# A change to a kernel

A Trainium2 kernel in raw Bass. Each change is traced through the code before it is run; then its result is given, and at the end why.

## The inputs

From the reference program:

~~~python
kernel_name = 'mk_xattn_ffn_d1_seqx_r8_d59c8d'
~~~

The reference program's inputs, by name, type and shape:

~~~text
x: float32 [64, 64, 256]
ctx_1024: float32 [64, 64, 128]
fside_BxSx2_0: float32 [64, 64, 2]
L0_xattn_Wq: float32 [256, 256]
L0_xattn_Wkv: float32 [128, 512]
L0_xattn_Wout: float32 [256, 256]
L0_xattn_bout: float32 [256]
L0_ffn_Wg: float32 [8, 256]
L0_ffn_W1: float32 [8, 176, 256]
L0_ffn_W2: float32 [8, 176, 256]
L0_ffn_W3: float32 [8, 256, 176]
~~~

## The kernel

This version passes the check below. Parts that the changes do not touch are left out, as marked.

~~~python
import math
from contextlib import ExitStack
import numpy as np
import concourse.bass as bass
from concourse import mybir
P = 128
ALU = mybir.AluOpType
ACT = mybir.ActivationFunctionType
F32 = mybir.dt.float32
BF16 = mybir.dt.bfloat16
I32 = mybir.dt.int32
U32 = mybir.dt.uint32
AX_X = mybir.AxisListType.X
MAGIC = 1.5 * 2.0 ** 23
EPS = 1e-5
class Turn:
    def __init__(self, i, c, u=2):
        self.i, self.c, self.u = i, c, u
    def plus(self, d):
        return Turn(self.i, self.c + d, self.u)
    def times(self, m, d=0):
        return self.i * (self.u * m) + (self.c * m + d)
    @property
    def n(self):
        return self.times(1)
    def slot(self, ring):
        return self.c % ring
    def round(self, ring):
        return self.i * (self.u // ring) + self.c // ring
    @property
    def par(self):
        return self.slot(2)
    @property
    def half(self):
        return self.round(2)
    def within(self, end):
        return not isinstance(self.i, int) or 0 <= self.n < end
def xattn_ffn_kernel(nc, x, ctx_in, pos, Wq, Wkv, Wout, bout, Wg, W1, W2, W3, out):
    B, N, D = x.shape
    CD = ctx_in.shape[2]
    E, H, _ = W1.shape
    TOKENS = B * N
    T = TOKENS // P
    KC = D // P
    HEADS, HD = 32, 8
    GH = 8
    G = HEADS // GH
    GW = GH * HD
    SCALE = float(np.float32(1.0) / np.sqrt(np.float32(HD)))
    HA = 96
    HB = H - HA
    OVER = HA - HB
    RC = TOKENS + P
    NBLK = 2 * TOKENS // P + E - 1
    SPARE = E - 1
    RW = D + 1
    NOWHERE = 1 << 20
    assert N == 64 and P == 2 * N and T % 2 == 0 and NBLK % 4 == 3 and CD == P and D == 2 * P
    x_rows = x.rearrange("b n d -> (b n) d")
# ... lines 60 to 62 left out
    routed = nc.dram_tensor("routed_rows", (E * RC + SPARE * P, RW), F32, kind="Internal").ap()
    results = nc.dram_tensor("result_rows", (2 * TOKENS, D), F32, kind="Internal").ap()
    with ExitStack() as es:
        def sb(name, shape, dt=F32):
            return es.enter_context(nc.sbuf_tensor(name, shape, dt))
        def sem(name):
            return es.enter_context(nc.semaphore(name))
        banks = [es.enter_context(nc.psum_tensor(f"bank{n}", [P, 512], F32)) for n in range(8)]
        ps_l, ps_pt, ps_qk, ps_vo, ps_nd, ps_tr = banks[0:2], banks[2:4], banks[4], banks[5], banks[6], banks[7]
        xres = sb("xres", [P, T, D])
        ctx_sb = sb("ctx_sb", [P, 2, CD])
        xn = sb("xn", [P, 2, D])
        stats = sb("stats", [P, 2, 6])
        mv1 = sb("mv1", [P, 2, 2])
        rstd1 = sb("rstd1", [P, 2])
        mv2 = sb("mv2", [P, 2, 2])
        rstd2 = sb("rstd2", [P, 2])
# ... lines 80 to 85 left out
        rot = sb("rot", [P, 512])
        kT = sb("kT", [P, 2, G, N])
        qbd = sb("qbd", [P, 2, G, P])
        km = sb("km", [P, 2, G, GH, N])
        vst = sb("vst", [P, 2, 2 * HEADS // 2, 32])
        rowmax = sb("rowmax", [P, 2, GH])
        shifted = sb("shifted", [P, 2, 512])
# ... lines 93 to 96 left out
        xs = sb("xs", [P, 2, 2, RW])
        x2T = sb("x2T", [P, D])
        top8 = sb("top8", [P, 8])
        idx8 = sb("idx8", [P, 8], U32)
        idxf = sb("idxf", [P, 2])
        onehot = sb("onehot", [P, 2, E])
        chosen = sb("chosen", [P, E], BF16)
        seen = sb("seen", [P, E], BF16)
        place = sb("place", [P, E])
        place2 = sb("place2", [P, 2, E])
        slotf = sb("slotf", [P, 2])
        slots = sb("slots", [P, 2, 2], I32)
        topv = sb("topv", [P, T, 2])
        ident = sb("ident", [P, P])
        tri = sb("tri", [P, P], BF16)
        ones_bf = sb("ones_bf", [P, P], BF16)
# ... lines 113 to 115 left out
        bout_sb = sb("bout_sb", [P, D])
# ... lines 117 to 123 left out
        region = sb("region", [P, E])
# ... lines 125 to 134 left out
        wgT = sb("wgT", [P, KC, E])
# ... lines 136 to 156 left out
        RB = 4
# ... lines 158 to 170 left out
        in_tile = [sem("in_even"), sem("in_odd")]
# ... lines 172 to 179 left out
        stats1_done, mv1_done, rstd1_done, xn_done, xb_done = (
            sem(s) for s in ("stats1_done", "mv1_done", "rstd1_done", "xn_done", "xb_done"))
        eps1_done, eps2_done = sem("eps1_done"), sem("eps2_done")
        xT_done, xT_sb, qk_done, v_done, v_sb = (sem(s) for s in ("xT_done", "xT_sb", "qk_done", "v_done", "v_sb"))
        rope_done, rot_done = sem("rope_done"), sem("rot_done")
        kT_done, kT_sb, qT_done, qT_sb, km_done = (sem(s) for s in ("kT_done", "kT_sb", "qT_done", "qT_sb", "km_done"))
        l_done, max_done, shift_done, exp_done, pt_done, pt_sb, pv_done = (
            sem(s) for s in ("l_done", "max_done", "shift_done", "exp_done", "pt_done", "pt_sb", "pv_done"))
        rden_done, norm_done, out_done, x1_done = (sem(s) for s in ("rden_done", "norm_done", "out_done", "x1_done"))
        stats2_done, mv2_done, rstd2_done, x2n_done = (
            sem(s) for s in ("stats2_done", "mv2_done", "rstd2_done", "x2n_done"))
        x2T_done, x2T_sb, gate_done, top_done, rank_done, rank_read, slot_done = (
            sem(s) for s in ("x2T_done", "x2T_sb", "gate_done", "top_done", "rank_done", "rank_read", "slot_done"))
        route_step = sem("route_step")
        chosen_done = sem("chosen_done")
        scattered = [sem("scattered_even"), sem("scattered_odd")]
# ... lines 196 to 208 left out
        N_POOL_CONST, N_DVE_CONST, N_W = 9, 13, 6
        NWT = E * KC * 2 + E
# ... lines 211 to 234 left out
        def apart(eng):
            eng.sem_inc(waits_over, 1)
        def wait_past(eng, semaphore, value):
            if not (isinstance(value, int) and value <= 0):
                eng.wait_ge(semaphore, value)
        def pipeline(eng, body):
            def do(stage, t, *args):
                if t.within(T):
                    stage(t, *args)
            for c in range(-3, 3):
                body(do, Turn(0, c))
            with eng.Fori(1, (T - 4) // 2) as i:
                body(do, Turn(i, 1))
                body(do, Turn(i, 2))
            for c in range(T - 3, T + 2):
                body(do, Turn(0, c))
        def blocks(eng, body, before, after, prepare=None):
            def do(stage, b):
                if b.within(NBLK):
                    stage(b)
            for c in range(-before, 7):
                body(do, Turn(0, c, 4))
            with eng.Fori(1, (NBLK - 7) // 4) as i:
                if prepare:
                    prepare(i)
                for c in range(3, 7):
                    body(do, Turn(i, c, 4))
            for c in range(NBLK - 4, NBLK + after):
                body(do, Turn(0, c, 4))
        def upto(value):
            return min(value, T) if isinstance(value, int) else value
        @block.sync
        def _(sp):
            def load_tile(t):
                wait_past(sp, xn_done, t.n - 1)
                apart(sp)
                wait_past(sp, xT_done, t.n - 1)
                apart(sp)
                sp.dma_start(xres[:, bass.ds(t.n, 1), :].rearrange("p a d -> p (a d)"),
                             x_rows[bass.ds(t.times(P), P), :]).then_inc(in_tile[t.par], 16)
                sp.dma_start(ctx_sb[:, t.par, :], ctx_rows[bass.ds(t.times(P), P), :]).then_inc(in_tile[t.par], 16)
            load_tile(Turn(0, 0))
            sp.dma_start(wkv_raw[:], Wkv).then_inc(w_in, 16)
# ... lines 278 to 325 left out
        def _(pool):
# ... lines 327 to 355 left out
            def rstd_of_x1(t):
                pool.wait_ge(mv2_done, t.n + 1)
                wait_past(pool, rstd2_done, t.n)
                apart(pool)
                nc.gpsimd.tensor_scalar(var_eps2[:], mv2[:, t.par, 1:2], EPS, None, ALU.add).then_inc(eps2_done, 1)
                pool.wait_ge(eps2_done, t.n + 1)
                wait_past(pool, x2n_done, t.times(3))
                nc.gpsimd.tensor_tensor(rstd2[:, t.par:t.par + 1], var_eps2[:], minus_half[:], ALU.pow)\
                    .then_inc(rstd2_done, 1)
            def add_bias(t):
                pool.wait_ge(w_in, 16 * N_W)
                pool.wait_ge(xn_done, t.n + 1)
                xt = xres[:, bass.ds(t.n, 1), :].rearrange("p a d -> p (a d)")
                nc.gpsimd.tensor_tensor(xt, xt, bout_sb[:], ALU.add).then_inc(xb_done, 1)
            def rotate(t):
                pool.wait_ge(rope_done, t.n + 1)
                wait_past(pool, qT_done, t.n)
                nc.gpsimd.tensor_tensor(rot[:], rope_a[:], rope_b[:], ALU.add).then_inc(rot_done, 1)
            def mask_keys(t):
                pool.wait_ge(kT_sb, t.n + 1)
                wait_past(pool, l_done, t.times(G, -G))
                for g in range(G):
                    nc.gpsimd.tensor_tensor(km[:, t.par, g], kT[:, t.par, g].unsqueeze(1).broadcast_to([P, GH, N]),
                                            mask[:].unsqueeze(2).broadcast_to([P, GH, N]), ALU.mult)\
                        .then_inc(km_done, 1)
            def scatter(t):
                pool.wait_ge(slot_done, t.n + 1)
                apart(pool)
                for k in range(2):
                    nc.gpsimd.indirect_dma_start(
                        routed[:, :], bass.IndirectOffsetOnAxis(ap=slots[:, t.par, k:k + 1], axis=0),
                        xs[:, t.par, k, :], None).then_inc(scattered[t.par], 16)
            pool.wait_ge(dve_const, N_DVE_CONST)
            def body(do, t):
                do(mask_keys, t.plus(1))
                do(scatter, t.plus(-3))
                do(rotate, t.plus(2))
                do(rstd_of_x, t.plus(3))
                do(add_bias, t.plus(2))
                do(rstd_of_x1, t.plus(-1))
            pipeline(pool, body)
            scatter(Turn(0, T - 1))
            def take_dest(b):
                pool.wait_ge(blk_in[b.slot(RB)], b.round(RB) * 16 + 16)
                wait_past(pool, y_out[b.slot(RB)], b.round(RB) * 16)
                apart(pool)
                nc.gpsimd.tensor_copy(blk_dest[:, b.slot(RB):b.slot(RB) + 1], xb[:, b.slot(RB), D:RW])\
                    .then_inc(dest_done, 1)
# ... lines 404 to 414 left out
            def ffn_body(do, b):
                do(take_dest, b)
                do(store_block, b.plus(-2))
            blocks(pool, ffn_body, 0, 2)
        @block.vector
        def _(dve):
            V = nc.vector
            def stats_of_x(t):
                dve.wait_ge(in_tile[t.par], t.half * 32 + 32)
                wait_past(dve, mv1_done, t.n)
                apart(dve)
                V.bn_stats(stats[:, 0, :], xres[:, bass.ds(t.n, 1), :].rearrange("p a d -> p (a d)"))\
                    .then_inc(stats1_done, 1)
                dve.wait_ge(stats1_done, t.n + 1)
                wait_past(dve, xn_done, t.n - 1)
                apart(dve)
                V.bn_aggr(mv1[:, t.par, :], stats[:, 0, :]).then_inc(mv1_done, 1)
            def normalise_x(t):
                dve.wait_ge(rstd1_done, t.n + 1)
                wait_past(dve, xT_done, t.n - 1)
                V.tensor_scalar(xn[:, t.par, :], xres[:, bass.ds(t.n, 1), :].rearrange("p a d -> p (a d)"),
                                mv1[:, t.par, 0:1], rstd1[:, t.par:t.par + 1], ALU.subtract, ALU.mult)\
                    .then_inc(xn_done, 1)
            def rope(t):
                dve.wait_ge(qk_done, t.n + 1)
                wait_past(dve, rot_done, t.n)
                cos = cos_t[:, bass.ds(t.n, 1), :].rearrange("p a c -> p (a c)")
                V.tensor_tensor(rope_a[:].rearrange("p (s c) -> p s c", c=4),
                                ps_qk[:].rearrange("p (s c) -> p s c", c=4),
                                cos.unsqueeze(1).broadcast_to([P, P, 4]), ALU.mult)
                for i in range(2):
                    sn = sin_t[:, bass.ds(t.n, 1), i, :].rearrange("p a c -> p (a c)")
                    o = rope_b[:].rearrange("p (s i h c) -> p s i h c", s=2 * G, i=2, c=4)[:, :, i]
                    q = ps_qk[:].rearrange("p (s i h c) -> p s i h c", s=2 * G, i=2, c=4)[:, :, 1 - i]
                    ins = V.tensor_tensor(o, q, sn.unsqueeze(1).unsqueeze(1).broadcast_to([P, 2 * G, GH, 4]), ALU.mult)
                ins.then_inc(rope_done, 1)
            def shift(t, g):
                l = ps_l[g % 2][:].rearrange("p (h k) -> p h k", k=N)
                dve.wait_ge(l_done, t.times(G, g + 1))
                wait_past(dve, shift_done, t.times(G, g - 1))
                V.tensor_reduce(rowmax[:, g % 2, :], l, AX_X, ALU.max).then_inc(max_done, 1)
                dve.wait_ge(max_done, t.times(G, g + 1))
                wait_past(dve, exp_done, t.times(G, g - 1))
                V.tensor_tensor(shifted[:, g % 2, :].rearrange("p (h k) -> p h k", k=N), l,
                                rowmax[:, g % 2, :].unsqueeze(2).broadcast_to([P, GH, N]), ALU.subtract)\
                    .then_inc(shift_done, 1)
            def normalise_attn(t):
                dve.wait_ge(pv_done, t.times(2, 2))
                wait_past(dve, norm_done, t.n)
                V.reciprocal(rden[:], ps_nd[:, D:2 * D]).then_inc(rden_done, 1)
                dve.wait_ge(rden_done, t.n + 1)
                wait_past(dve, out_done, t.n)
                V.tensor_tensor(attnT[:], ps_nd[:, 0:D], rden[:], ALU.mult).then_inc(norm_done, 1)
            def residual(t):
                xt = xres[:, bass.ds(t.n, 1), :].rearrange("p a d -> p (a d)")
                dve.wait_ge(out_done, t.n + 1)
                dve.wait_ge(xb_done, t.n + 1)
                V.tensor_tensor(xt, ps_vo[:, 0:D], xt, ALU.add).then_inc(x1_done, 1)
                dve.wait_ge(x1_done, t.n + 1)
                wait_past(dve, mv2_done, t.n)
                apart(dve)
                V.bn_stats(stats[:, 1, :], xt).then_inc(stats2_done, 1)
                dve.wait_ge(stats2_done, t.n + 1)
                wait_past(dve, x2n_done, t.times(3))
                apart(dve)
                V.bn_aggr(mv2[:, t.par, :], stats[:, 1, :]).then_inc(mv2_done, 1)
            def normalise_x1(t):
                xt = xres[:, bass.ds(t.n, 1), :].rearrange("p a d -> p (a d)")
                dve.wait_ge(rstd2_done, t.n + 1)
                wait_past(dve, scattered[t.par], t.half * 32)
                wait_past(dve, x2T_done, t.n)
                for k in range(2):
                    V.tensor_scalar(xs[:, t.par, k, 0:D], xt, mv2[:, t.par, 0:1], rstd2[:, t.par:t.par + 1],
                                    ALU.subtract, ALU.mult).then_inc(x2n_done, 1)
                V.tensor_copy(xs[:, t.par, :, D:RW],
                              dest[:, bass.ds(t.n, 1), :].rearrange("p a k -> p (a k)").unsqueeze(2))\
                    .then_inc(x2n_done, 1)
            def choose(t):
                scores = ps_tr[:, 0:E]
                dve.wait_ge(gate_done, t.n + 1)
                wait_past(dve, slot_done, t.n)
                apart(dve)
                V.max(top8[:], scores).then_inc(route_step, 1)
                dve.wait_ge(route_step, t.times(6, 1))
                apart(dve)
                V.max_index(idx8[:], top8[:], scores).then_inc(route_step, 1)
                V.tensor_copy(topv[:, bass.ds(t.n, 1), :].rearrange("p a k -> p (a k)"), top8[:, 0:2])
                dve.wait_ge(route_step, t.times(6, 2))
                V.tensor_copy(idxf[:], idx8[:, 0:2]).then_inc(route_step, 1)
                dve.wait_ge(route_step, t.times(6, 3))
                V.tensor_tensor(onehot[:], iota_e[:].unsqueeze(1).broadcast_to([P, 2, E]),
                                idxf[:].unsqueeze(2).broadcast_to([P, 2, E]), ALU.is_equal).then_inc(route_step, 1)
                dve.wait_ge(route_step, t.times(6, 4))
                wait_past(dve, rank_done, t.n)
                V.tensor_tensor(chosen[:], onehot[:, 0, :], onehot[:, 1, :], ALU.add).then_inc(top_done, 1)
            def allot(t):
                dve.wait_ge(rank_done, t.n + 1)
                wait_past(dve, chosen_done, t.n)
                V.tensor_tensor(place[:], ps_tr[:, E:2 * E], region[:], ALU.add).then_inc(rank_read, 1)
                V.tensor_tensor(seen[:], seen[:], chosen[:], ALU.add).then_inc(chosen_done, 1)
                dve.wait_ge(rank_read, t.n + 1)
                V.tensor_tensor(place2[:], onehot[:], place[:].unsqueeze(1).broadcast_to([P, 2, E]), ALU.mult)\
                    .then_inc(route_step, 1)
                dve.wait_ge(route_step, t.times(6, 5))
                V.tensor_reduce(slotf[:], place2[:], AX_X, ALU.add).then_inc(route_step, 1)
                dve.wait_ge(route_step, t.times(6, 6))
                V.tensor_copy(slots[:, t.par, :], slotf[:]).then_inc(slot_done, 1)
            steps = [0]
            def step(ins):
                steps[0] += 1
                ins.then_inc(dve_step, 1)
                dve.wait_ge(dve_step, steps[0])
# ... lines 527 to 558 left out
            V.tensor_scalar(af, af, 3.1415925, -3.1415925, ALU.min, ALU.max).then_inc(rope_tables, 1)
            dve.wait_ge(rope_tables, 4)
            def body(do, t):
                do(normalise_x1, t.plus(-2))
                do(shift, t, 1)
                do(normalise_attn, t.plus(-1))
                do(shift, t, 2)
                do(stats_of_x, t.plus(3))
                do(rope, t.plus(2))
                do(shift, t, 3)
                do(choose, t.plus(-2))
                do(normalise_x, t.plus(3))
                do(residual, t.plus(-1))
                do(shift, t.plus(1), 0)
                do(allot, t.plus(-2))
            pipeline(dve, body)
            dve.wait_ge(cnt_done, 1)
            tabs = [0]
            def tab(ins):
                tabs[0] += 1
                ins.then_inc(tab_step, 1)
                dve.wait_ge(tab_step, tabs[0])
# ... lines 581 to 619 left out
            def copy_y(b):
                dve.wait_ge(y_done, b.n + 1)
                wait_past(dve, y_out[b.slot(RB)], b.round(RB) * 16)
                V.tensor_copy(y_sb[:, b.slot(RB), :], ps_y[b.par][:, 0:D]).then_inc(y_copied, 1)
# ... lines 624 to 645 left out
        def _(act):
            S = nc.scalar
# ... lines 648 to 658 left out
                                           ps_vo[64 * o:64 * o + 64, D:2 * D].rearrange(
                                               "p (j q d) -> p j q d", q=2, d=HD)[:, :, q], ACT.Copy)
                ins.then_inc(v_sb, 1)
            def copy_kT(t):
                act.wait_ge(kT_done, t.n + 1)
                wait_past(act, km_done, t.times(G, -G))
                for b in range(2):
                    ins = S.activation(kT[64 * b:64 * b + 64, t.par], ps_tr[0:64, :].rearrange(
                        "p (g b k) -> p g b k", g=G, b=2)[:, :, b], ACT.Copy)
                ins.then_inc(kT_sb, 1)
            def copy_qT(t):
                act.wait_ge(qT_done, t.n + 1)
                wait_past(act, l_done, t.times(G, -G))
                for b in range(2):
                    ins = S.activation(qbd[64 * b:64 * b + 64, t.par, :, 64 * b:64 * b + 64], ps_tr[0:64, :].rearrange(
                        "p (g b k) -> p g b k", g=G, b=2)[:, :, b], ACT.Copy)
                ins.then_inc(qT_sb, 1)
            def exponential(t, g):
                act.wait_ge(shift_done, t.times(G, g + 1))
                wait_past(act, pt_done, t.times(G, g - 1))
                S.activation(expd[:, g % 2, :], shifted[:, g % 2, :], ACT.Exp, scale=SCALE).then_inc(exp_done, 1)
            def copy_pT(t, g):
                act.wait_ge(pt_done, t.times(G, g + 1))
                wait_past(act, pv_done, t.times(2, g // 2 - 1))
                S.activation(pT[:, g, :], ps_pt[g % 2][:], ACT.Copy).then_inc(pt_sb, 1)
            def copy_x2T(t):
                act.wait_ge(x2T_done, t.n + 1)
                wait_past(act, gate_done, t.n)
                S.activation(x2T[:], ps_tr[:, 0:D], ACT.Copy).then_inc(x2T_sb, 1)
# ... lines 688 to 695 left out
                .then_inc(wg_sb, 1)
            act.wait_ge(dve_const, N_DVE_CONST)
            def body(do, t):
                do(copy_kT, t.plus(1))
                do(exponential, t, 1)
                do(copy_xT, t.plus(2))
                do(copy_pT, t, 0)
                do(copy_qT, t.plus(1))
                do(exponential, t, 2)
                do(copy_v, t.plus(1))
                do(copy_pT, t, 1)
                do(copy_x2T, t.plus(-2))
                do(exponential, t, 3)
                do(copy_pT, t, 2)
                do(exponential, t.plus(1), 0)
                do(copy_pT, t, 3)
            pipeline(act, body)
            for n in range(0, NWT, 2):
                act.wait_ge(wt_done, n + 1)
# ... lines 715 to 726 left out
            def ffn_body(do, b):
                do(silu, b)
                do(copy_xbT, b.plus(1))
# ... lines 730 to 738 left out
        def _(pe):
            M = nc.tensor
            def transpose_x(t):
                pe.wait_ge(xn_done, t.n + 1)
                pe.wait_ge(in_tile[t.par], t.half * 32 + 32)
                wait_past(pe, kT_sb, t.n)
                for c in range(KC):
                    M.transpose(ps_tr[:, c * P:(c + 1) * P], xn[:, t.par, c * P:(c + 1) * P], ident[:])
                M.transpose(ps_tr[:, D:D + P], ctx_sb[:, t.par, :], ident[:]).then_inc(xT_done, 1)
# ... lines 748 to 759 left out
                        ins = M.matmul(ps_vo[64 * o:64 * o + 64, D + b * P:D + (b + 1) * P],
                                       xT[:, t.par, D + 64 * b:D + 64 * b + 64], wv_p[:, o, :], start=True, stop=True)
                ins.then_inc(v_done, 1)
            def transpose_rot(first, done):
                apart(pe)
                for g in range(G):
                    ins = M.transpose(ps_tr[0:GW, g * P:(g + 1) * P], rot[:, first + g * GW:first + (g + 1) * GW],
                                      ident[:])
                ins.then_inc(done, 1)
            def transpose_k(t):
                pe.wait_ge(rot_done, t.n + 1)
                wait_past(pe, qT_sb, t.n)
                wait_past(pe, rank_read, t.n - 3)
                transpose_rot(D, kT_done)
            def transpose_q(t):
                pe.wait_ge(kT_sb, t.n + 1)
                pe.wait_ge(xT_sb, upto(t.n + 2))
                transpose_rot(0, qT_done)
            def logits(t, g):
                pe.wait_ge(km_done, t.times(G, g + 1))
                if g == 0:
                    pe.wait_ge(qT_sb, t.n + 1)
                wait_past(pe, shift_done, t.times(G, g - 1))
                M.matmul(ps_l[g % 2][:], qbd[:, t.par, g, :], km[:, t.par, g].rearrange("p h k -> p (h k)"),
                         start=True, stop=True).then_inc(l_done, 1)
# ... lines 785 to 808 left out
            def project_out(t):
                pe.wait_ge(norm_done, t.n + 1)
                pe.wait_ge(v_sb, upto(t.n + 3))
                for c in range(KC):
                    ins = M.matmul(ps_vo[:, 0:D], attnT[:, c * P:(c + 1) * P], wout_sb[:, c, :],
                                   start=(c == 0), stop=(c == KC - 1))
                ins.then_inc(out_done, 1)
            def transpose_x1(t):
                pe.wait_ge(x2n_done, t.times(3, 3))
                pe.wait_ge(qT_sb, upto(t.n + 4))
                wait_past(pe, rank_read, t.n)
                for c in range(KC):
                    ins = M.transpose(ps_tr[:, c * P:(c + 1) * P], xs[:, t.par, 0, c * P:(c + 1) * P], ident[:])
                ins.then_inc(x2T_done, 1)
            def score(t):
                pe.wait_ge(x2T_sb, t.n + 1)
                for c in range(KC):
                    ins = M.matmul(ps_tr[:, 0:E], x2T[:, c * P:(c + 1) * P], wgT[:, c, :],
                                   start=(c == 0), stop=(c == KC - 1))
                ins.then_inc(gate_done, 1)
            def rank(t):
                pe.wait_ge(top_done, t.n + 1)
                wait_past(pe, chosen_done, t.n)
                M.matmul(ps_tr[:, E:2 * E], tri[:], chosen[:], start=True, stop=False)
                M.matmul(ps_tr[:, E:2 * E], ones_bf[:], seen[:], start=False, stop=True).then_inc(rank_done, 1)
            pe.wait_ge(pool_const, N_POOL_CONST)
            pe.wait_ge(w_in, 16 * N_W)
            for c in range(KC):
# ... lines 837 to 839 left out
            pe.wait_ge(dve_const, N_DVE_CONST)
            def body(do, t):
                do(logits, t, 2)
                do(transpose_k, t.plus(1))
                do(transpose_p, t, 0)
                do(transpose_x, t.plus(2))
                do(attend, t.plus(-1), 1)
                do(logits, t, 3)
                do(transpose_q, t.plus(1))
                do(transpose_p, t, 1)
                do(project_v, t.plus(1))
                do(project_qk, t.plus(2))
                do(transpose_x1, t.plus(-2))
                do(logits, t.plus(1), 0)
                do(transpose_p, t, 2)
                do(attend, t, 0)
                do(score, t.plus(-2))
                do(project_out, t.plus(-1))
                do(logits, t.plus(1), 1)
                do(transpose_p, t, 3)
                do(rank, t.plus(-2))
            pipeline(pe, body)
            pe.wait_ge(chosen_done, T)
            pe.wait_ge(x1_done, T)
# ... lines 864 to 895 left out
            def load_experts(i):
                pe.load(ahead, exp_i[0:1, bass.ds(i * RB, 2 * RB)])
                experts[:] = [pe.snap(r, min_val=0, max_val=E - 1) for r in ahead]
# ... lines 899 to 936 left out
_INS = ['x', 'ctx_1024', 'fside_BxSx2_0', 'L0_xattn_Wq', 'L0_xattn_Wkv', 'L0_xattn_Wout', 'L0_xattn_bout',
        'L0_ffn_Wg', 'L0_ffn_W1', 'L0_ffn_W2', 'L0_ffn_W3']
def kernel(**inputs):
# ... lines 940 to 945 left out
    for name in _INS:
        a = _np.ascontiguousarray(inputs[name])
        arrays[f"in_{name}_dram"] = a
        args.append(nc.dram_tensor(f"in_{name}_dram", a.shape, _mybir.dt.from_np(a.dtype), kind="ExternalInput").ap())
    args.append(nc.dram_tensor("out_0_dram", (64, 64, 256), _mybir.dt.float32, kind="ExternalOutput").ap())
# ... lines 951 to 954 left out
~~~

## The check

Each version is built for the chip and then run in the instruction-level simulator with its race detector on. The run must end, and the outputs must be finite and agree with the reference within bounds. A version can fail by a data race, a semaphore race, a deadlock, NaN or inf, wrong values, a read of memory that it has not written, or a refusal by the build. The simulator fills memory that was never written with NaN and refuses most reads of bytes that still belong to an earlier tile.

## Change 1, to the kernel above

~~~diff
--- before.py
+++ after.py
@@ -70,6 +70,7 @@
         banks = [es.enter_context(nc.psum_tensor(f"bank{n}", [P, 512], F32)) for n in range(8)]
         ps_l, ps_pt, ps_qk, ps_vo, ps_nd, ps_tr = banks[0:2], banks[2:4], banks[4], banks[5], banks[6], banks[7]
         xres = sb("xres", [P, T, D])
+        x_sb = sb("x_sb", [P, 2, D])
         ctx_sb = sb("ctx_sb", [P, 2, CD])
         xn = sb("xn", [P, 2, D])
         stats = sb("stats", [P, 2, 6])
@@ -98,13 +99,11 @@
         x2T = sb("x2T", [P, D])
         top8 = sb("top8", [P, 8])
         idx8 = sb("idx8", [P, 8], U32)
-        idxf = sb("idxf", [P, 2])
         onehot = sb("onehot", [P, 2, E])
         chosen = sb("chosen", [P, E], BF16)
         seen = sb("seen", [P, E], BF16)
         place = sb("place", [P, E])
         place2 = sb("place2", [P, 2, E])
-        slotf = sb("slotf", [P, 2])
         slots = sb("slots", [P, 2, 2], I32)
         topv = sb("topv", [P, T, 2])
         ident = sb("ident", [P, P])
@@ -182,12 +181,13 @@
         eps1_done, eps2_done = sem("eps1_done"), sem("eps2_done")
         xT_done, xT_sb, qk_done, v_done, v_sb = (sem(s) for s in ("xT_done", "xT_sb", "qk_done", "v_done", "v_sb"))
         rope_done, rot_done = sem("rope_done"), sem("rot_done")
-        kT_done, kT_sb, qT_done, qT_sb, km_done = (sem(s) for s in ("kT_done", "kT_sb", "qT_done", "qT_sb", "km_done"))
+        kqT_done, kT_sb, qT_sb, km_done = (sem(s) for s in ("kqT_done", "kT_sb", "qT_sb", "km_done"))
         l_done, max_done, shift_done, exp_done, pt_done, pt_sb, pv_done = (
             sem(s) for s in ("l_done", "max_done", "shift_done", "exp_done", "pt_done", "pt_sb", "pv_done"))
         rden_done, norm_done, out_done, x1_done = (sem(s) for s in ("rden_done", "norm_done", "out_done", "x1_done"))
         stats2_done, mv2_done, rstd2_done, x2n_done = (
             sem(s) for s in ("stats2_done", "mv2_done", "rstd2_done", "x2n_done"))
+        x2c_done = sem("x2c_done")
         x2T_done, x2T_sb, gate_done, top_done, rank_done, rank_read, slot_done = (
             sem(s) for s in ("x2T_done", "x2T_sb", "gate_done", "top_done", "rank_done", "rank_read", "slot_done"))
         route_step = sem("route_step")
@@ -241,12 +241,12 @@
             def do(stage, t, *args):
                 if t.within(T):
                     stage(t, *args)
-            for c in range(-3, 3):
+            for c in range(-4, 5):
                 body(do, Turn(0, c))
-            with eng.Fori(1, (T - 4) // 2) as i:
+            with eng.Fori(2, (T - 6) // 2) as i:
                 body(do, Turn(i, 1))
                 body(do, Turn(i, 2))
-            for c in range(T - 3, T + 2):
+            for c in range(T - 5, T + 3):
                 body(do, Turn(0, c))
         def blocks(eng, body, before, after, prepare=None):
             def do(stage, b):
@@ -266,12 +266,11 @@
         @block.sync
         def _(sp):
             def load_tile(t):
-                wait_past(sp, xn_done, t.n - 1)
+                wait_past(sp, xb_done, t.n - 1)
                 apart(sp)
                 wait_past(sp, xT_done, t.n - 1)
                 apart(sp)
-                sp.dma_start(xres[:, bass.ds(t.n, 1), :].rearrange("p a d -> p (a d)"),
-                             x_rows[bass.ds(t.times(P), P), :]).then_inc(in_tile[t.par], 16)
+                sp.dma_start(x_sb[:, t.par, :], x_rows[bass.ds(t.times(P), P), :]).then_inc(in_tile[t.par], 16)
                 sp.dma_start(ctx_sb[:, t.par, :], ctx_rows[bass.ds(t.times(P), P), :]).then_inc(in_tile[t.par], 16)
             load_tile(Turn(0, 0))
             sp.dma_start(wkv_raw[:], Wkv).then_inc(w_in, 16)
@@ -359,27 +358,33 @@
                 apart(pool)
                 nc.gpsimd.tensor_scalar(var_eps2[:], mv2[:, t.par, 1:2], EPS, None, ALU.add).then_inc(eps2_done, 1)
                 pool.wait_ge(eps2_done, t.n + 1)
-                wait_past(pool, x2n_done, t.times(3))
+                wait_past(pool, x2n_done, t.times(2))
                 nc.gpsimd.tensor_tensor(rstd2[:, t.par:t.par + 1], var_eps2[:], minus_half[:], ALU.pow)\
                     .then_inc(rstd2_done, 1)
+            def normalise_x(t):
+                pool.wait_ge(rstd1_done, t.n + 1)
+                wait_past(pool, xT_done, t.n - 1)
+                apart(pool)
+                nc.gpsimd.tensor_scalar(xn[:, t.par, :], x_sb[:, t.par, :], mv1[:, t.par, 0:1],
+                                        rstd1[:, t.par:t.par + 1], ALU.subtract, ALU.mult).then_inc(xn_done, 1)
             def add_bias(t):
                 pool.wait_ge(w_in, 16 * N_W)
-                pool.wait_ge(xn_done, t.n + 1)
-                xt = xres[:, bass.ds(t.n, 1), :].rearrange("p a d -> p (a d)")
-                nc.gpsimd.tensor_tensor(xt, xt, bout_sb[:], ALU.add).then_inc(xb_done, 1)
+                nc.gpsimd.tensor_tensor(xres[:, bass.ds(t.n, 1), :].rearrange("p a d -> p (a d)"),
+                                        x_sb[:, t.par, :], bout_sb[:], ALU.add).then_inc(xb_done, 1)
             def rotate(t):
                 pool.wait_ge(rope_done, t.n + 1)
-                wait_past(pool, qT_done, t.n)
+                wait_past(pool, kqT_done, t.n)
                 nc.gpsimd.tensor_tensor(rot[:], rope_a[:], rope_b[:], ALU.add).then_inc(rot_done, 1)
-            def mask_keys(t):
+            def mask_keys(t, first):
                 pool.wait_ge(kT_sb, t.n + 1)
                 wait_past(pool, l_done, t.times(G, -G))
-                for g in range(G):
+                for g in range(first, first + 2):
                     nc.gpsimd.tensor_tensor(km[:, t.par, g], kT[:, t.par, g].unsqueeze(1).broadcast_to([P, GH, N]),
                                             mask[:].unsqueeze(2).broadcast_to([P, GH, N]), ALU.mult)\
                         .then_inc(km_done, 1)
             def scatter(t):
                 pool.wait_ge(slot_done, t.n + 1)
+                pool.wait_ge(x2c_done, t.n + 1)
                 apart(pool)
                 for k in range(2):
                     nc.gpsimd.indirect_dma_start(
@@ -387,14 +392,15 @@
                         xs[:, t.par, k, :], None).then_inc(scattered[t.par], 16)
             pool.wait_ge(dve_const, N_DVE_CONST)
             def body(do, t):
-                do(mask_keys, t.plus(1))
+                do(mask_keys, t.plus(1), 0)
+                do(rstd_of_x1, t.plus(-2))
+                do(mask_keys, t.plus(1), 2)
+                do(rotate, t.plus(2))
+                do(rstd_of_x, t.plus(4))
+                do(normalise_x, t.plus(4))
+                do(add_bias, t.plus(4))
                 do(scatter, t.plus(-3))
-                do(rotate, t.plus(2))
-                do(rstd_of_x, t.plus(3))
-                do(add_bias, t.plus(2))
-                do(rstd_of_x1, t.plus(-1))
             pipeline(pool, body)
-            scatter(Turn(0, T - 1))
             def take_dest(b):
                 pool.wait_ge(blk_in[b.slot(RB)], b.round(RB) * 16 + 16)
                 wait_past(pool, y_out[b.slot(RB)], b.round(RB) * 16)
@@ -423,18 +429,12 @@
                 dve.wait_ge(in_tile[t.par], t.half * 32 + 32)
                 wait_past(dve, mv1_done, t.n)
                 apart(dve)
-                V.bn_stats(stats[:, 0, :], xres[:, bass.ds(t.n, 1), :].rearrange("p a d -> p (a d)"))\
-                    .then_inc(stats1_done, 1)
+                V.bn_stats(stats[:, 0, :], x_sb[:, t.par, :]).then_inc(stats1_done, 1)
+            def mean_of_x(t):
                 dve.wait_ge(stats1_done, t.n + 1)
                 wait_past(dve, xn_done, t.n - 1)
                 apart(dve)
                 V.bn_aggr(mv1[:, t.par, :], stats[:, 0, :]).then_inc(mv1_done, 1)
-            def normalise_x(t):
-                dve.wait_ge(rstd1_done, t.n + 1)
-                wait_past(dve, xT_done, t.n - 1)
-                V.tensor_scalar(xn[:, t.par, :], xres[:, bass.ds(t.n, 1), :].rearrange("p a d -> p (a d)"),
-                                mv1[:, t.par, 0:1], rstd1[:, t.par:t.par + 1], ALU.subtract, ALU.mult)\
-                    .then_inc(xn_done, 1)
             def rope(t):
                 dve.wait_ge(qk_done, t.n + 1)
                 wait_past(dve, rot_done, t.n)
@@ -448,77 +448,82 @@
                     q = ps_qk[:].rearrange("p (s i h c) -> p s i h c", s=2 * G, i=2, c=4)[:, :, 1 - i]
                     ins = V.tensor_tensor(o, q, sn.unsqueeze(1).unsqueeze(1).broadcast_to([P, 2 * G, GH, 4]), ALU.mult)
                 ins.then_inc(rope_done, 1)
-            def shift(t, g):
-                l = ps_l[g % 2][:].rearrange("p (h k) -> p h k", k=N)
+            def grouped_logits(g):
+                return ps_l[g % 2][:].rearrange("p (h k) -> p h k", k=N)
+            def peak(t, g):
                 dve.wait_ge(l_done, t.times(G, g + 1))
                 wait_past(dve, shift_done, t.times(G, g - 1))
-                V.tensor_reduce(rowmax[:, g % 2, :], l, AX_X, ALU.max).then_inc(max_done, 1)
+                V.tensor_reduce(rowmax[:, g % 2, :], grouped_logits(g), AX_X, ALU.max).then_inc(max_done, 1)
+            def shift(t, g):
                 dve.wait_ge(max_done, t.times(G, g + 1))
                 wait_past(dve, exp_done, t.times(G, g - 1))
-                V.tensor_tensor(shifted[:, g % 2, :].rearrange("p (h k) -> p h k", k=N), l,
+                V.tensor_tensor(shifted[:, g % 2, :].rearrange("p (h k) -> p h k", k=N), grouped_logits(g),
                                 rowmax[:, g % 2, :].unsqueeze(2).broadcast_to([P, GH, N]), ALU.subtract)\
                     .then_inc(shift_done, 1)
-            def normalise_attn(t):
+            def invert_sums(t):
                 dve.wait_ge(pv_done, t.times(2, 2))
                 wait_past(dve, norm_done, t.n)
                 V.reciprocal(rden[:], ps_nd[:, D:2 * D]).then_inc(rden_done, 1)
+            def normalise_attn(t):
                 dve.wait_ge(rden_done, t.n + 1)
                 wait_past(dve, out_done, t.n)
                 V.tensor_tensor(attnT[:], ps_nd[:, 0:D], rden[:], ALU.mult).then_inc(norm_done, 1)
+            def row(t):
+                return xres[:, bass.ds(t.n, 1), :].rearrange("p a d -> p (a d)")
             def residual(t):
-                xt = xres[:, bass.ds(t.n, 1), :].rearrange("p a d -> p (a d)")
                 dve.wait_ge(out_done, t.n + 1)
                 dve.wait_ge(xb_done, t.n + 1)
-                V.tensor_tensor(xt, ps_vo[:, 0:D], xt, ALU.add).then_inc(x1_done, 1)
+                V.tensor_tensor(row(t), ps_vo[:, 0:D], row(t), ALU.add).then_inc(x1_done, 1)
+            def stats_of_x1(t):
                 dve.wait_ge(x1_done, t.n + 1)
                 wait_past(dve, mv2_done, t.n)
                 apart(dve)
-                V.bn_stats(stats[:, 1, :], xt).then_inc(stats2_done, 1)
+                V.bn_stats(stats[:, 1, :], row(t)).then_inc(stats2_done, 1)
+            def mean_of_x1(t):
                 dve.wait_ge(stats2_done, t.n + 1)
-                wait_past(dve, x2n_done, t.times(3))
+                wait_past(dve, x2n_done, t.times(2))
                 apart(dve)
                 V.bn_aggr(mv2[:, t.par, :], stats[:, 1, :]).then_inc(mv2_done, 1)
             def normalise_x1(t):
-                xt = xres[:, bass.ds(t.n, 1), :].rearrange("p a d -> p (a d)")
                 dve.wait_ge(rstd2_done, t.n + 1)
                 wait_past(dve, scattered[t.par], t.half * 32)
                 wait_past(dve, x2T_done, t.n)
-                for k in range(2):
-                    V.tensor_scalar(xs[:, t.par, k, 0:D], xt, mv2[:, t.par, 0:1], rstd2[:, t.par:t.par + 1],
-                                    ALU.subtract, ALU.mult).then_inc(x2n_done, 1)
+                V.tensor_scalar(xs[:, t.par, 0, 0:D], row(t), mv2[:, t.par, 0:1], rstd2[:, t.par:t.par + 1],
+                                ALU.subtract, ALU.mult).then_inc(x2n_done, 1)
                 V.tensor_copy(xs[:, t.par, :, D:RW],
                               dest[:, bass.ds(t.n, 1), :].rearrange("p a k -> p (a k)").unsqueeze(2))\
                     .then_inc(x2n_done, 1)
-            def choose(t):
-                scores = ps_tr[:, 0:E]
+            def best_scores(t):
                 dve.wait_ge(gate_done, t.n + 1)
                 wait_past(dve, slot_done, t.n)
                 apart(dve)
-                V.max(top8[:], scores).then_inc(route_step, 1)
-                dve.wait_ge(route_step, t.times(6, 1))
+                V.max(top8[:], ps_vo[:, 0:E]).then_inc(route_step, 1)
+            def best_experts(t):
+                dve.wait_ge(route_step, t.times(4, 1))
                 apart(dve)
-                V.max_index(idx8[:], top8[:], scores).then_inc(route_step, 1)
+                V.max_index(idx8[:], top8[:], ps_vo[:, 0:E]).then_inc(route_step, 1)
                 V.tensor_copy(topv[:, bass.ds(t.n, 1), :].rearrange("p a k -> p (a k)"), top8[:, 0:2])
-                dve.wait_ge(route_step, t.times(6, 2))
-                V.tensor_copy(idxf[:], idx8[:, 0:2]).then_inc(route_step, 1)
-                dve.wait_ge(route_step, t.times(6, 3))
+            def mark_choices(t):
+                dve.wait_ge(route_step, t.times(4, 2))
                 V.tensor_tensor(onehot[:], iota_e[:].unsqueeze(1).broadcast_to([P, 2, E]),
-                                idxf[:].unsqueeze(2).broadcast_to([P, 2, E]), ALU.is_equal).then_inc(route_step, 1)
-                dve.wait_ge(route_step, t.times(6, 4))
+                                idx8[:, 0:2].unsqueeze(2).broadcast_to([P, 2, E]), ALU.is_equal).then_inc(route_step, 1)
+            def join_choices(t):
+                dve.wait_ge(route_step, t.times(4, 3))
                 wait_past(dve, rank_done, t.n)
                 V.tensor_tensor(chosen[:], onehot[:, 0, :], onehot[:, 1, :], ALU.add).then_inc(top_done, 1)
-            def allot(t):
+            def place_tokens(t):
                 dve.wait_ge(rank_done, t.n + 1)
                 wait_past(dve, chosen_done, t.n)
-                V.tensor_tensor(place[:], ps_tr[:, E:2 * E], region[:], ALU.add).then_inc(rank_read, 1)
+                V.tensor_tensor(place[:], ps_vo[:, E:2 * E], region[:], ALU.add).then_inc(rank_read, 1)
                 V.tensor_tensor(seen[:], seen[:], chosen[:], ALU.add).then_inc(chosen_done, 1)
+            def select_places(t):
                 dve.wait_ge(rank_read, t.n + 1)
                 V.tensor_tensor(place2[:], onehot[:], place[:].unsqueeze(1).broadcast_to([P, 2, E]), ALU.mult)\
                     .then_inc(route_step, 1)
-                dve.wait_ge(route_step, t.times(6, 5))
-                V.tensor_reduce(slotf[:], place2[:], AX_X, ALU.add).then_inc(route_step, 1)
-                dve.wait_ge(route_step, t.times(6, 6))
-                V.tensor_copy(slots[:, t.par, :], slotf[:]).then_inc(slot_done, 1)
+            def set_slots(t):
+                dve.wait_ge(route_step, t.times(4, 4))
+                with nc.allow_low_precision(reason="sums of one row number and zeros"):
+                    V.tensor_reduce(slots[:, t.par, :], place2[:], AX_X, ALU.add).then_inc(slot_done, 1)
             steps = [0]
             def step(ins):
                 steps[0] += 1
@@ -559,18 +564,30 @@
             V.tensor_scalar(af, af, 3.1415925, -3.1415925, ALU.min, ALU.max).then_inc(rope_tables, 1)
             dve.wait_ge(rope_tables, 4)
             def body(do, t):
+                do(peak, t, 1)
+                do(residual, t.plus(-2))
+                do(shift, t, 1)
+                do(stats_of_x1, t.plus(-2))
+                do(rope, t.plus(2))
+                do(mean_of_x1, t.plus(-2))
+                do(peak, t, 2)
+                do(shift, t, 2)
+                do(invert_sums, t.plus(-1))
                 do(normalise_x1, t.plus(-2))
-                do(shift, t, 1)
                 do(normalise_attn, t.plus(-1))
-                do(shift, t, 2)
-                do(stats_of_x, t.plus(3))
-                do(rope, t.plus(2))
+                do(peak, t, 3)
+                do(best_scores, t.plus(-3))
                 do(shift, t, 3)
-                do(choose, t.plus(-2))
-                do(normalise_x, t.plus(3))
-                do(residual, t.plus(-1))
+                do(best_experts, t.plus(-3))
+                do(stats_of_x, t.plus(4))
+                do(mark_choices, t.plus(-3))
+                do(mean_of_x, t.plus(4))
+                do(join_choices, t.plus(-3))
+                do(peak, t.plus(1), 0)
+                do(place_tokens, t.plus(-3))
                 do(shift, t.plus(1), 0)
-                do(allot, t.plus(-2))
+                do(select_places, t.plus(-3))
+                do(set_slots, t.plus(-3))
             pipeline(dve, body)
             dve.wait_ge(cnt_done, 1)
             tabs = [0]
@@ -659,19 +676,24 @@
                                            ps_vo[64 * o:64 * o + 64, D:2 * D].rearrange(
                                                "p (j q d) -> p j q d", q=2, d=HD)[:, :, q], ACT.Copy)
                 ins.then_inc(v_sb, 1)
+            def transposed_halves(first):
+                for o in range(2):
+                    for b in range(2):
+                        yield o, b, ps_tr[64 * o:64 * o + 64, first:first + D].rearrange(
+                            "p (g b k) -> p g b k", g=G // 2, b=2)[:, :, b]
             def copy_kT(t):
-                act.wait_ge(kT_done, t.n + 1)
+                act.wait_ge(kqT_done, t.n + 1)
                 wait_past(act, km_done, t.times(G, -G))
-                for b in range(2):
-                    ins = S.activation(kT[64 * b:64 * b + 64, t.par], ps_tr[0:64, :].rearrange(
-                        "p (g b k) -> p g b k", g=G, b=2)[:, :, b], ACT.Copy)
+                for o, b, ps in transposed_halves(0):
+                    ins = S.activation(kT[64 * b:64 * b + 64, t.par].rearrange("p (g o) k -> p g o k", o=2)[:, :, o],
+                                       ps, ACT.Copy)
                 ins.then_inc(kT_sb, 1)
             def copy_qT(t):
-                act.wait_ge(qT_done, t.n + 1)
+                act.wait_ge(kqT_done, t.n + 1)
                 wait_past(act, l_done, t.times(G, -G))
-                for b in range(2):
-                    ins = S.activation(qbd[64 * b:64 * b + 64, t.par, :, 64 * b:64 * b + 64], ps_tr[0:64, :].rearrange(
-                        "p (g b k) -> p g b k", g=G, b=2)[:, :, b], ACT.Copy)
+                for o, b, ps in transposed_halves(D):
+                    ins = S.activation(qbd[64 * b:64 * b + 64, t.par, :, 64 * b:64 * b + 64].rearrange(
+                        "p (g o) k -> p g o k", o=2)[:, :, o], ps, ACT.Copy)
                 ins.then_inc(qT_sb, 1)
             def exponential(t, g):
                 act.wait_ge(shift_done, t.times(G, g + 1))
@@ -681,6 +703,10 @@
                 act.wait_ge(pt_done, t.times(G, g + 1))
                 wait_past(act, pv_done, t.times(2, g // 2 - 1))
                 S.activation(pT[:, g, :], ps_pt[g % 2][:], ACT.Copy).then_inc(pt_sb, 1)
+            def copy_x1n(t):
+                act.wait_ge(x2n_done, t.times(2, 1))
+                wait_past(act, scattered[t.par], t.half * 32)
+                S.activation(xs[:, t.par, 1, 0:D], xs[:, t.par, 0, 0:D], ACT.Copy).then_inc(x2c_done, 1)
             def copy_x2T(t):
                 act.wait_ge(x2T_done, t.n + 1)
                 wait_past(act, gate_done, t.n)
@@ -696,19 +722,20 @@
                 .then_inc(wg_sb, 1)
             act.wait_ge(dve_const, N_DVE_CONST)
             def body(do, t):
+                do(copy_pT, t, 0)
                 do(copy_kT, t.plus(1))
+                do(copy_qT, t.plus(1))
                 do(exponential, t, 1)
-                do(copy_xT, t.plus(2))
-                do(copy_pT, t, 0)
-                do(copy_qT, t.plus(1))
-                do(exponential, t, 2)
                 do(copy_v, t.plus(1))
                 do(copy_pT, t, 1)
+                do(exponential, t, 2)
+                do(copy_xT, t.plus(3))
+                do(copy_pT, t, 2)
+                do(copy_x1n, t.plus(-2))
+                do(exponential, t, 3)
                 do(copy_x2T, t.plus(-2))
-                do(exponential, t, 3)
-                do(copy_pT, t, 2)
+                do(copy_pT, t, 3)
                 do(exponential, t.plus(1), 0)
-                do(copy_pT, t, 3)
             pipeline(act, body)
             for n in range(0, NWT, 2):
                 act.wait_ge(wt_done, n + 1)
@@ -741,7 +768,7 @@
             def transpose_x(t):
                 pe.wait_ge(xn_done, t.n + 1)
                 pe.wait_ge(in_tile[t.par], t.half * 32 + 32)
-                wait_past(pe, kT_sb, t.n)
+                wait_past(pe, qT_sb, t.n - 1)
                 for c in range(KC):
                     M.transpose(ps_tr[:, c * P:(c + 1) * P], xn[:, t.par, c * P:(c + 1) * P], ident[:])
                 M.transpose(ps_tr[:, D:D + P], ctx_sb[:, t.par, :], ident[:]).then_inc(xT_done, 1)
@@ -760,21 +787,15 @@
                         ins = M.matmul(ps_vo[64 * o:64 * o + 64, D + b * P:D + (b + 1) * P],
                                        xT[:, t.par, D + 64 * b:D + 64 * b + 64], wv_p[:, o, :], start=True, stop=True)
                 ins.then_inc(v_done, 1)
-            def transpose_rot(first, done):
-                apart(pe)
-                for g in range(G):
-                    ins = M.transpose(ps_tr[0:GW, g * P:(g + 1) * P], rot[:, first + g * GW:first + (g + 1) * GW],
-                                      ident[:])
-                ins.then_inc(done, 1)
-            def transpose_k(t):
+            def transpose_kq(t):
                 pe.wait_ge(rot_done, t.n + 1)
-                wait_past(pe, qT_sb, t.n)
-                wait_past(pe, rank_read, t.n - 3)
-                transpose_rot(D, kT_done)
-            def transpose_q(t):
-                pe.wait_ge(kT_sb, t.n + 1)
                 pe.wait_ge(xT_sb, upto(t.n + 2))
-                transpose_rot(0, qT_done)
+                wait_past(pe, x2T_sb, t.n - 3)
+                for first, into in ((D, 0), (0, D)):
+                    for c in range(KC):
+                        ins = M.transpose(ps_tr[:, into + c * P:into + (c + 1) * P],
+                                          rot[:, first + c * P:first + (c + 1) * P], ident[:])
+                ins.then_inc(kqT_done, 1)
             def logits(t, g):
                 pe.wait_ge(km_done, t.times(G, g + 1))
                 if g == 0:
@@ -809,28 +830,31 @@
             def project_out(t):
                 pe.wait_ge(norm_done, t.n + 1)
                 pe.wait_ge(v_sb, upto(t.n + 3))
+                wait_past(pe, rank_read, t.n - 1)
                 for c in range(KC):
                     ins = M.matmul(ps_vo[:, 0:D], attnT[:, c * P:(c + 1) * P], wout_sb[:, c, :],
                                    start=(c == 0), stop=(c == KC - 1))
                 ins.then_inc(out_done, 1)
             def transpose_x1(t):
-                pe.wait_ge(x2n_done, t.times(3, 3))
+                pe.wait_ge(x2n_done, t.times(2, 1))
                 pe.wait_ge(qT_sb, upto(t.n + 4))
-                wait_past(pe, rank_read, t.n)
+                pe.wait_ge(xT_sb, upto(t.n + 6))
                 for c in range(KC):
                     ins = M.transpose(ps_tr[:, c * P:(c + 1) * P], xs[:, t.par, 0, c * P:(c + 1) * P], ident[:])
                 ins.then_inc(x2T_done, 1)
             def score(t):
                 pe.wait_ge(x2T_sb, t.n + 1)
+                pe.wait_ge(x1_done, upto(t.n + 2))
+                pe.wait_ge(v_sb, upto(t.n + 5))
                 for c in range(KC):
-                    ins = M.matmul(ps_tr[:, 0:E], x2T[:, c * P:(c + 1) * P], wgT[:, c, :],
+                    ins = M.matmul(ps_vo[:, 0:E], x2T[:, c * P:(c + 1) * P], wgT[:, c, :],
                                    start=(c == 0), stop=(c == KC - 1))
                 ins.then_inc(gate_done, 1)
             def rank(t):
                 pe.wait_ge(top_done, t.n + 1)
                 wait_past(pe, chosen_done, t.n)
-                M.matmul(ps_tr[:, E:2 * E], tri[:], chosen[:], start=True, stop=False)
-                M.matmul(ps_tr[:, E:2 * E], ones_bf[:], seen[:], start=False, stop=True).then_inc(rank_done, 1)
+                M.matmul(ps_vo[:, E:2 * E], tri[:], chosen[:], start=True, stop=False)
+                M.matmul(ps_vo[:, E:2 * E], ones_bf[:], seen[:], start=False, stop=True).then_inc(rank_done, 1)
             pe.wait_ge(pool_const, N_POOL_CONST)
             pe.wait_ge(w_in, 16 * N_W)
             for c in range(KC):
@@ -840,24 +864,23 @@
             pe.wait_ge(dve_const, N_DVE_CONST)
             def body(do, t):
                 do(logits, t, 2)
-                do(transpose_k, t.plus(1))
                 do(transpose_p, t, 0)
-                do(transpose_x, t.plus(2))
+                do(transpose_kq, t.plus(1))
                 do(attend, t.plus(-1), 1)
                 do(logits, t, 3)
-                do(transpose_q, t.plus(1))
+                do(project_v, t.plus(1))
                 do(transpose_p, t, 1)
-                do(project_v, t.plus(1))
-                do(project_qk, t.plus(2))
-                do(transpose_x1, t.plus(-2))
+                do(transpose_x, t.plus(3))
+                do(score, t.plus(-3))
                 do(logits, t.plus(1), 0)
                 do(transpose_p, t, 2)
                 do(attend, t, 0)
-                do(score, t.plus(-2))
-                do(project_out, t.plus(-1))
+                do(transpose_x1, t.plus(-2))
+                do(rank, t.plus(-3))
                 do(logits, t.plus(1), 1)
                 do(transpose_p, t, 3)
-                do(rank, t.plus(-2))
+                do(project_qk, t.plus(3))
+                do(project_out, t.plus(-1))
             pipeline(pe, body)
             pe.wait_ge(chosen_done, T)
             pe.wait_ge(x1_done, T)
~~~

### Trace

1. The hunks, in order.
- New SBUF `x_sb` [P,2,D]; `idxf` and `slotf` removed.
- `kT_done` and `qT_done` merge into `kqT_done`; new `x2c_done`.
- `pipeline`: prologue -4..4, loop 5..T-6, epilogue T-5..T+2.
- `load_tile`: x goes to `x_sb[:, t.par]`; it waits on `xb_done` instead of `xn_done`.
- Pool: `x2n_done` counts 2 per tile; `normalise_x` moves here; `add_bias` reads `x_sb`, writes `xres` and loses its `xn_done` wait; `mask_keys` split; `scatter` waits on `x2c_done`; the trailing scatter is dropped.
- DVE: stages split; `route_step` counts 4 per tile; scores and ranks read from `ps_vo`; `slots` reduced directly to I32; new body order.
- ACT: k and q copied from one `ps_tr` fill; new `copy_x1n`; new order.
- PE: `transpose_kq`; `score` and `rank` write `ps_vo`; new waits and order.

2. Turns. The output (64,64,256) gives T=32. The prologue covers -4..4. `Fori(2,13)` gives 2i+1 and 2i+2, so 5..26. The epilogue covers 27..34. Offsets span +4 to -3: tile 0 at +4 is turn -4, and tile 31 at -3 is turn 34. Inside the loop tiles run 2..30, so `upto` needs no clamp there: `xT_sb` t.n+6 at turn 26 is 30.

3. `x_sb`, read after write. DVE `stats_of_x` waits on `in_tile`. Pool `normalise_x(t)` waits `rstd1_done >= t.n+1`. `rstd_of_x` is left out, so its own wait is not seen. `add_bias(t)` waits only on `w_in`. Its waits come after the `rstd1_done` wait in the same Pool stream, so whatever that wait established also holds for it. The order after the load therefore rests on the chain `in_tile`, `mv1_done`, `rstd1_done`, whose middle link is not printed.

4. `x_sb`, write after read. The load of tile n waits `xb_done >= n-1` and `xT_done >= n-1`; slot `par` was last used by tile n-2. For n=2 both waits are for 1. `xb_done` covers `add_bias(0)`. `transpose_x(0)` waited `xn_done >= 1`, so `xT_done >= 1` covers `normalise_x(0)`. The `bn_stats` read is covered through the same `rstd1_done` chain. For n=31 the waits are for 30, tile 29. `xn` is rewritten only after `xT_done >= t.n-1`. `residual` waits `xb_done >= t.n+1` before reading `xres`.

5. Is `ps_tr` shared safely? PE order in turn t: `transpose_kq(t+1)`, `transpose_x(t+3)`, `transpose_x1(t-2)`. All readers are now ACT.
- kq(t+1) waits `xT_sb >= t+3` (copy of tile t+2, last turn) and `x2T_sb >= t-2` (tile t-3, last turn).
- x(t+3) waits `qT_sb >= t+2`, the copy of q(t+1). There is no `kT_sb` wait, but `copy_kT` precedes `copy_qT` on ACT. The Trainium skill, "PSUM — Partial Sum Buffer", calls the ScalarE queue strict FIFO; the k reads are issued earlier on that queue than the instruction that increments `qT_sb`.
- x1(t-2) waits `qT_sb >= t+2` and `xT_sb >= t+4`, the copy of x(t+3).
- Tile 0: x(0) at turn -3 skips its wait. x(1) at turn -2 waits `qT_sb >= 0`, which `wait_past` skips.

6. That skipped wait needs following. At turn -3, PE runs `transpose_x(0)`, then `project_qk(0)`. At turn -2 it runs `transpose_x(1)` into the same columns. Has `copy_xT(0)` finished? `project_qk(0)` consumes the SBUF copy of xT. Its lines and those of `copy_xT` are left out, so the `xT_sb` wait that would close this is not printed. At turn -1, kq(0) waits `xT_sb >= 2`. No printed line shows a fault here.

7. Layout of k and q. Chunk c of 128 columns holds groups 2c and 2c+1 on partitions 64·o. The source is [64, g=2, 64] and the destination takes group index 2g+o. With G=4 and GW=64 this matches the old layout.

8. Is `ps_vo` shared safely? PE order in turn t: `project_v(t+1)`, `score(t-3)`, `rank(t-3)`, `project_out(t-1)`.
- score(t-3) waits `x1_done >= t-1` (residual(t-2), this turn) and `v_sb >= t+2` (copy_v(t+1)).
- rank waits `top_done`, which follows `best_scores` and `best_experts` through `route_step` 1 to 3.
- project_out(t-1) waits `rank_read >= t-2`, which is place_tokens(t-3).
- `start=True` opens each group, and no two groups are open at once.

9. The new order puts `project_v(t+1)`, writing columns D:2D, after `project_out(t-2)` of the previous turn. DVE `residual(t-2)` reads `ps_vo[:, 0:D]` as the second stage of turn t. The PSUM page states that two engines on one bank and quadrant collide even at disjoint columns. What orders the read before the write?
- In the old order `residual(t-1)` ran before `shift(t+1,0)`, and the next turn's `logits(t,2)` waited on that shift.
- In the new order `logits(t,3)` precedes `project_v` and waits `shift_done >= 4t+2`, which is shift(t,1).
- DVE runs peak(t,1), residual(t-2), shift(t,1), so the residual is issued before the shift. At t=5 the wait is for 22, after residual(3).
- At t=30, the last `project_v` (tile 31) is still behind `logits(30,3)`.
- ACT `copy_v` follows the projection, so it is also behind the residual. `best_scores` follows `gate_done`, which follows `v_sb`.
The order is carried by in-order issue on DVE plus the shift's increment. The waits of `project_v` are left out.

10. `xs`. `x2n_done` gets two increments per tile. `transpose_x1` and `copy_x1n` wait for 2n+1. Can the second instruction supply that count? Both increments come from one DVE stream, scalar op first, and columns 0:D and D:RW are disjoint. `scatter` waits `x2c_done` for slot k=1 and `slot_done`, later in DVE order, for the dest column. Rewrites wait on `scattered[par]`, and scatter(n-2) itself waited on `copy_x1n(n-2)`, which covers the ACT read.

11. Routing counts. Increments per tile: max, max_index, onehot, place2, which makes 4, matching waits 1 to 4. `best_scores(n)` waits `slot_done >= n`, protecting `top8`, `onehot` and `place2`. The rewrite of `slots[par]` is covered because `normalise_x1(n)` waited for scatter(n-2).

12. Deadlock in turn t? Pool `rstd_of_x1(t-2)` needs mean_of_x1(t-2). That follows DVE `rope(t+2)`, which needs `rot_done >= t+2` and `project_qk(t+2)`, both from the previous turn. `normalise_x1(t-2)` needs scatter(t-4), from the previous turn. score(t-3) needs `copy_v(t+1)`, which follows `project_v`, earlier on PE. `transpose_x(t+3)` needs `xn` from the previous turn. `place_tokens` needs rank, which needs `join_choices`, earlier on DVE. peak(t+1,0) needs logits issued before rank. No cycle forms.

13. Operands. Pool touches SBUF only. Each DVE instruction has one PSUM input at most. U32 `idx8` is converted to fp32 on read, and the values are small. The I32 reduce carries `allow_low_precision`, and row numbers stay far below 2^24. `x_sb` adds 2 KiB per partition.

14. Forecast. No printed line yields a certain fault. The riskiest access is `project_v` writing `ps_vo` beside `residual`, closed by `wait_past(pe, shift_done, t.times(G, g - 1))` in `logits(t,3)`. The remaining risks are the same-queue orderings and the prologue reuse of `ps_tr`. The version is expected to pass.

Verdict before the run: it passes the check (chance of passing: 66 in 100).

### Result

The version failed with a data race.

~~~text
PsumBankConflict: PSUM bank conflict (core 0): PE WRITE(bank5) and the earlier DVE READ(bank5) both use PSUM bank 5, partitions 0-31, and nothing orders them: the earlier instruction is DVE instruction #942 and engine PE is only synchronized with DVE instructions through #941.
Prior Instruction I-2446 : DVE TensorTensor wait:S[chosen_done]>=30 out=[dt.float32@place_set:[[8, 128], [1, 8]]] in=[dt.float32@bank5_set+8:[[512, 128], [1, 8]], dt.float32@region_set:[[8, 128], [1, 8]]] op=AluOpType.add  update:S[rank_read]++1
Current Instruction I-5335 :  PE Matmult wait:S[v_sb]>=32 out=[dt.float32@bank5_set:[[512, 128], [1, 8]]] in=[dt.float32@wgT_set:[[16, 128], [1, 8]], dt.float32@x2T_set:[[256, 128], [1, 128]]] start_tensor_calc=True stop_tensor_calc=False tile_size=(128, 128) tile_position=(0, 0) 
~~~

## Trying a fix

The message pairs `place_tokens(30)`, reading `ps_vo[:, E:2 * E]` after `chosen_done` 30, with the first matmul of `score(31)`, after `v_sb` 32. DVE #942 increments `rank_read`, but PE has synchronized only through #941. In earlier turns the preceding `project_out` waits for this read. Turn 33 would need `project_out(32)`, which `within(T)` drops, so nothing stands before `score(31)` in turn 34. Its clamped wait `x1_done` >= 32 is met by `residual(31)`, early in turn 33, before `place_tokens(30)`. Moving scores from `ps_tr` to `ps_vo` while deleting `wait_past(pe, rank_read, t.n)` from `transpose_x1` set this off. Score n needs `rank_read` >= n. Placing it in `score` protects the writer in every turn. Elsewhere at the tail, `score` still orders `ps_tr` reuse by `x2T_sb`.

~~~diff
--- before.py
+++ after.py
@@ -845,4 +845,5 @@
             def score(t):
                 pe.wait_ge(x2T_sb, t.n + 1)
+                wait_past(pe, rank_read, t.n)
                 pe.wait_ge(x1_done, upto(t.n + 2))
                 pe.wait_ge(v_sb, upto(t.n + 5))
~~~

For `score(31)` the new wait asks for `rank_read` >= 31, the increment of `place_tokens(30)`, so the read precedes the write. It adds no cycle: that read belongs to the previous turn and needs only `rank(30)`, issued earlier on PE. Tile 0 skips the wait, and `v_sb` remains the last wait before the matmul. The remaining risk is a second fault after the pipeline or in left-out stages, which this late failure could have hidden. Chance of passing: 85 in 100.

The patched version passed the check.

The run confirms that the one wait in `score` closes the race, and the check found no further fault behind it; the patched version was not run on a chip. It cures the fault and keeps the whole change: where `project_out(n+1)` runs, it already waits for the same count. "needs only `rank(30)`" is false: `place_tokens(30)` also waits for `chosen_done` 30 and follows earlier DVE work, all issued without `score(31)`.

## Why change 1 failed

The rule comes from the message and from the Trainium skill, "PSUM — Partial Sum Buffer": two engines on one bank and quadrant collide even at disjoint columns, here 0:8 and 8:16. Before the change, the `rank_read` wait ahead of `score` kept the read first. A chip is exposed too (not run): `rank(30)` releases the read while PE moves on to `score(31)`, and a collision gives an error status and wrong reads.

The trace in hindsight. Step 8 went wrong. It says "score(t-3) waits `x1_done >= t-1` (residual(t-2), this turn)" and "project_out(t-1) waits `rank_read >= t-2`". It assumed both hold on every turn and never ran turns 33 and 34. It also never asked what orders `score(n)` after `place_tokens(n-1)`.

Step 2 dismissed the clamp for the loop only: "`upto` needs no clamp there". It did not carry the clamp or the dropped stages into the epilogue, though both are printed.

Step 1 reduced the PE hunks to "new waits and order", so the removed `rank_read` wait was never listed. Its old place no longer fits: in the new order `transpose_x1(31)` precedes `rank(30)`, so waiting there for `place_tokens(30)` would deadlock. The patched version has the wait in `score`, after `rank(30)`.

Step 14 says "No printed line yields a certain fault". That is false: the printed body order, `within(T)` and the waits of `score` and `rank` leave the read of `place_tokens(30)` unordered before `score(31)`.

The counts in steps 2, 9 and 13 recount correctly.

To carry over. When a PSUM write is ordered after another engine's read of the same bank only through a later tile's semaphore or a neighbouring stage, rerun the last turns by hand: a count clamped to T, or a stage skipped past the last tile, may no longer cover that read. When a buffer moves to another bank, find the new home of each wait that guarded its readers.
